# A change to a kernel

A Trainium2 kernel in raw Bass. Each change is traced through the code before it is run; then its result is given, and at the end why.

## The inputs

From the reference program:

~~~python
kernel_name = 'mk_macaron_d2_jaxref_r8_26ffb4'
~~~

The reference program's inputs, by name, type and shape:

~~~text
L0_attn_hidden_states: float32 [16, 256, 128]
L0_attn_attention_mask: int32 [4, 512]
L0_attn_Wq: float32 [128, 128]
L0_attn_bq: float32 [128]
L0_attn_Wqa: float32 [128, 128]
L0_attn_bqa: float32 [128]
L0_attn_Wk: float32 [128, 128]
L0_attn_bk: float32 [128]
L0_attn_Wka: float32 [128, 128]
L0_attn_bka: float32 [128]
L0_attn_Wv: float32 [128, 128]
L0_attn_bv: float32 [128]
L0_attn_gamma: float32 [128]
L0_attn_beta: float32 [128]
L0_ffn_gate_w: float32 [16, 128]
L0_ffn_w_gate_up: float32 [16, 128, 128]
L0_ffn_w_down: float32 [16, 64, 128]
L0_ffn_shared_w_gate: float32 [352, 128]
L0_ffn_shared_w_up: float32 [352, 128]
L0_ffn_shared_w_down: float32 [128, 352]
L0_ffn_shared_gate_w: float32 [1, 128]
L1_attn_Wq: float32 [128, 128]
L1_attn_bq: float32 [128]
L1_attn_Wk: float32 [128, 128]
L1_attn_bk: float32 [128]
L1_ffn_Wr1: float32 [64, 128]
L1_ffn_br1: float32 [64]
L1_ffn_Wr2: float32 [8, 64]
L1_ffn_br2: float32 [8]
L1_ffn_W1: float32 [8, 512, 128]
L1_ffn_b1: float32 [8, 512]
L1_ffn_W2: float32 [8, 128, 512]
L1_ffn_b2: float32 [8, 128]
~~~

## The kernel

This version passes the check below. Parts that the changes do not touch are left out, as marked.

~~~python
import math
from contextlib import ExitStack
import concourse.bass as bass
from concourse import mybir
ALU = mybir.AluOpType
ACT = mybir.ActivationFunctionType
F32 = mybir.dt.float32
F32R = mybir.dt.float32r
U32 = mybir.dt.uint32
AX_X = mybir.AxisListType.X
P = 128
D = 128
TILES = 4
GTOK = TILES * P
SEQ = 256
GROUPS = 8
E0, F0 = 16, 64
PAIRS = E0 // 2
# ... lines 19 to 21 left out
E1, H1 = 8, 512
CH1 = H1 // P
N1 = E1 * CH1
RING = 4
ALL = GROUPS * TILES
SLOTS = GTOK
TOKENS = GROUPS * GTOK
# ... lines 29 to 40 stand in the diff
BIG = 1.0e30
INV = float(D) ** -0.5
# ... lines 43 to 45 left out
W0_COLS = C_SD + len(SH_ROWS) * D
W0_PARTS = 4
# ... lines 48 to 58 stand in the diff
SMALL_COLS = 0
# ... lines 60 to 68 stand in the diff
    with ExitStack() as ctx:
        def sb(name, shape, dt=F32):
            return ctx.enter_context(nc.sbuf_tensor(name, shape, dt))
# ... lines 72 to 78 stand in the diff
                pass
            return high, sb(name + "_low", [P, cols], F32R), raw
        with nc.sbuf_tensor("staged", [P, STAGES, REC], F32R) as staged:
            pass
        w0h, w0l, w0raw = split_weights("w0", W0_COLS)
        with nc.sbuf_tensor("experts_raw", [P, E1, REC], F32) as experts_raw:
            pass
        experts = sb("experts", [P, E1, REC], F32R)
        work = sb("work", [P, 2, RING, GTOK])
        with nc.sbuf_tensor("attn", [P, 2, RING, GTOK], F32) as attn:
# ... lines 89 to 91 left out
        with nc.sbuf_tensor("ysb", [P, 2, BLOCKS, D], F32) as ysb:
            pass
        with nc.sbuf_tensor("sel_raw", [64, PAIRS + 2, P], F32) as sel_raw:
            pass
        sel = sb("sel", [64, PAIRS + 2, P], F32R)
        xn = sb("xn", [P, 2, TILES, D])
        xT = sb("xT", [P, 2, GTOK])
        xh, xl = sb("xh", [P, 2, GTOK], F32R), sb("xl", [P, 2, GTOK], F32R)
# ... lines 100 to 106 stand in the diff
        yT = sb("yT", [P, GTOK])
        hr = sb("hr", [65, GTOK])
        st = sb("st", [P, 2, TILES, 6])
        mv = sb("mv", [P, 2, TILES, 2])
# ... lines 111 to 117 stand in the diff
        hold = sb("hold", [P, 2])
        rt = sb("rt", [P, 8, TILES * (E0 + 1)])
        mx = sb("mx", [P, 8, TILES])
# ... lines 121 to 151 stand in the diff
        YB = [bank[3], bank[4]]
        Y0, CB, TB, RB = bank[4], bank[5], bank[6], bank[6]
# ... lines 154 to 162 stand in the diff
        s_raw1, s_raw2 = sem("s_w1_loaded"), sem("s_w2_loaded")
        s_w12h, s_w12l = sem("s_w12_high"), sem("s_w12_low")
        s_wh, s_wl = sem("s_weights_high"), sem("s_weights_low")
        s_mhalf, s_sel, s_hr1 = sem("s_minus_half"), sem("s_selectors"), sem("s_hr_ones")
        s_bhi, s_blo = sem("s_bias_rows_high"), sem("s_bias_rows_low")
        s_out = sem("s_out")
        s_ve, s_rstd, s_xn = sem("s_var_eps"), sem("s_rstd"), sem("s_xn")
        s_T, s_xh, s_xl = sem("s_xn_transposed"), sem("s_xT_high"), sem("s_xT_low")
        s_ct = sem("s_comb_transposed_copied")
        s_yT, s_xo = sem("s_yT"), sem("s_x_updated_by_ffn")
        s_oT = sem("s_out_transposed")
        r0 = {n: sem("s0_" + n) for n in ("chain", "logits", "d", "exp", "comb", "combT")}
# ... lines 175 to 189 stand in the diff
        m_up, m_he, m_hiA, m_hiD, m_lo, m_Y = (sem("m_" + n) for n in ("up", "gelu_f", "high_act", "high_dve", "low", "down"))
        m_ye, m_yT, m_yo = (sem("m_" + n) for n in ("y_biased", "y_transposed", "y_rows"))
        m_yb = [sem(f"m_y_loaded{p}") for p in (0, 1)]
        A0N = ("ln", "ln_of_1", "one", "two", "ve1", "rstd1", "ve2", "rstd2", "xn", "T", "hT", "q", "k", "qt", "v", "qT", "kT", "l1",
               "d1", "vc", "e1", "wq", "pool", "mixed", "l2", "mixt", "d2", "e2", "w2", "pk")
        a0 = {n: sem("a0_" + n) for n in A0N}
        A1N = ("ln", "ln_of_1", "one", "two", "ve1", "rstd1", "xn", "xnc", "T", "xT", "q", "k", "qT", "kT", "s", "nmax", "e", "a",
               "aT", "aTc", "o")
        a1 = {n: sem("a1_" + n) for n in A1N}
        block = ctx.enter_context(nc.Block())
        def tile_of(g, j):
            return X[:, bass.ds(g * TILES + j, 1), :]
        def group_of(g):
# ... lines 203 to 208 stand in the diff
            if k < PAIRS:
                return w[:, C_D + k * D:C_D + (k + 1) * D]
# ... lines 211 to 219 left out
        def rows(k):
            return P if k < PAIRS else SH_ROWS[k - PAIRS]
        class Chain:
            def __init__(self, eng, s, base, n=0):
                self.eng, self.s, self.base, self.n = eng, s, base, n
            def mark(self, ins):
                self.n += 1
                ins.then_inc(self.s, 1)
            def need(self):
                self.eng.wait_ge(self.s, self.base + self.n)
        def ffn_groups(eng, f, kind, occ, back, finish, then=None, to=None):
# ... lines 231 to 255 left out
        def _(sp):
            sp.dma_start(X[:, 0:TILES, :], x_dram[:, 0:TILES, :]).then_inc(s_x0, 16)
            sp.dma_start(small[:, 0:FIRST_SMALL], small_in[:, 0:FIRST_SMALL]).then_inc(s_small, 16)
            for n in range(W0_PARTS):
                part = slice(n * W0_PART, (n + 1) * W0_PART)
                sp.dma_start(w0raw[:, part], w0_in[:, part]).then_inc(s_raw[n], 16)
# ... lines 262 to 289 stand in the diff
                sp.dma_start(staged[:, t % STAGES, :].bitcast(F32), experts[:, bass.ds(e, 1), :].bitcast(F32))\
                    .then_inc(m_w[t % STAGES], 16)
            def load_y(u, g):
                q = GROUPS * u + g
                if g == 0:
                    for p in (0, 1):
                        done = (MOE_TILES * (u + 1) + 1 - p) // 2
# ... lines 297 to 311 stand in the diff
                    load_y(u, g)
                    if u and g >= 2:
# ... lines 314 to 316 left out
            sp.wait_ge(s_out, 16 * GROUPS)
        @block.gpsimd
        def _(pool):
# ... lines 320 to 323 left out
            def power(s_in, s_done, n, p):
                pool.wait_ge(s_in, n + 1)
                nc.gpsimd.tensor_tensor(rstd[:, p, :], ve[:, p, :], mhalf[:], ALU.pow).then_inc(s_done, 1)
# ... lines 327 to 350 left out
            def step0(n, p, second, norm):
                if norm and second:
                    power(a0["ve2"], a0["rstd2"], n + 1, 1 - p)
                for k in (0, 1):
                    pool.wait_ge(s_w12h, n * 2 + k + 1)
                    high, low = slice(2 * k * H1, (2 * k + 1) * H1), slice((2 * k + 1) * H1, (2 * k + 2) * H1)
                    one = bass.ds(n, 1)
                    nc.gpsimd.tensor_tensor(experts[:, one, low], experts_raw[:, one, low], experts[:, one, high].bitcast(F32),
                                            ALU.subtract).then_inc(s_w12l, 1)
                if norm:
                    if isinstance(n, int) and n == GROUPS - 2:
                        power(s_ve, s_rstd, GROUPS, 0)
                    else:
                        power(a0["ve1"], a0["rstd1"], n + 2, p)
            def step1(n, p, second, norm):
                if norm and second:
# ... lines 367 to 411 stand in the diff
            ffn_groups(pool, 1, 0, 1, ffn0, none)
# ... lines 413 to 418 left out
        def _(act):
            A = nc.scalar.activation
            def w0_high(n):
                part = slice(n * W0_PART, (n + 1) * W0_PART)
                act.wait_ge(s_raw[n], 16)
                A(w0h[:, part], w0raw[:, part], ACT.Copy).then_inc(s_wh, 1)
            def take_xT(m, p):
                act.wait_ge(s_T, m + 1)
                A(xT[:, p, :], TB[:], ACT.Copy)
                A(xh[:, p, :], TB[:], ACT.Copy).then_inc(s_xh, 1)
# ... lines 429 to 474 left out
            def route_rows(u):
                for g in range(GROUPS):
                    q, p = GROUPS * u + g, g % 2
                    act.wait_ge(m_T, q + 1)
                    A(xT[:, p, :], TB[:], ACT.Copy).then_inc(m_xT, 1)
                    act.wait_ge(m_hid, q + 1)
                    if q:
# ... lines 482 to 488 stand in the diff
                    t = MOE_TILES * u + i
                    act.wait_ge(m_gT, t + 1)
                    A(xh[:, t % 2, :], TB[:], ACT.Copy).then_inc(m_xh, 1)
# ... lines 492 to 517 left out
            def attn0():
# ... lines 519 to 525 left out
                def step(n, p, second, norm):
# ... lines 527 to 532 left out
                    for k in (0, 1):
                        high, low = slice(2 * k * H1, (2 * k + 1) * H1), slice((2 * k + 1) * H1, (2 * k + 2) * H1)
# ... lines 535 to 551 left out
            def attn1():
# ... lines 553 to 556 left out
                def step(n, p, second, norm):
# ... lines 558 to 560 left out
                    A(attn[:, 0, p, :], bank[p][:], ACT.Identity, bias=cst("bq1")).then_inc(a1["qT"], 1)
# ... lines 562 to 565 left out
                    act.wait_ge(a1["xn"], n + 1)
                    if not (isinstance(n, int) and n < 2):
                        act.wait_ge(a1["o"], n - 1)
                    A(t4(comb_bc[:, p, :]), xn[:, p], ACT.Copy).then_inc(a1["xnc"], 1)
# ... lines 570 to 576 left out
                        ahead1(n + 1, 1 - p)
# ... lines 578 to 585 stand in the diff
            ffn_groups(act, 1, 0, 1, back0, finish0)
# ... lines 587 to 590 left out
        def _(pe):
# ... lines 592 to 596 left out
            def transpose4(dst, src, n=P):
                for j in range(TILES):
                    last = nc.tensor.transpose(dst[0:n, j * P:(j + 1) * P], src(j), ident)
                return last
# ... lines 601 to 689 left out
            def start_a0(n, p):
                pe.wait_ge(a0["hT"], n + 1)
                MM(bank[p][:], cst("wq"), xT[:, p, :], start=True, stop=True).then_inc(a0["q"], 1)
            def keys(n, p):
                MM(bank[2 + p][:], cst("wk"), xT[:, p, :], start=True, stop=True).then_inc(a0["k"], 1)
            def start_a1(n, p):
                pe.wait_ge(a1["xT"], n + 1)
                MM(bank[2 + p][:], cst("wk1"), xT[:, p, :], start=True, stop=True).then_inc(a1["k"], 1)
                if not (isinstance(n, int) and n < 2):
                    pe.wait_ge(a1["two"], n - 1)
                MM(bank[p][:], cst("wq1"), xT[:, p, :], start=True, stop=True).then_inc(a1["q"], 1)
# ... lines 701 to 707 stand in the diff
                    pe.wait_ge(a0["hT"], 1)
                out_T(s_yT, r + 1)
            def route_rows(u):
                def front(g):
                    q, p = GROUPS * u + g, g % 2
# ... lines 713 to 719 stand in the diff
                    pe.wait_ge(m_xT, q + 1)
                    if q:
                        pe.wait_ge(m_ge, q)
                    MM(bank[7][0:64, :], cst("wr1"), xT[:, p, :], start=True, stop=True).then_inc(m_hid, 1)
# ... lines 724 to 733 left out
                    if q:
                        pe.wait_ge(m_pos, q)
# ... lines 736 to 745 left out
            def moe(u):
                pe.wait_ge(s_ones, 1)
# ... lines 748 to 757 stand in the diff
                    n = t * CH1 + c
# ... lines 759 to 798 left out
            def tok_major(dst, src, w, bias=None):
                if bias is not None:
                    row = brow[:, bias, :].unsqueeze(1).broadcast_to([64, TILES, D])
# ... lines 802 to 806 left out
            def attn0():
                tri0, tri1 = cst("tri0"), cst("tri1")
# ... lines 809 to 867 left out
            def attn1():
                def weights_T(n, p):
                    pe.wait_ge(a1["a"], n + 1)
                    for j in range(TILES):
                        for h in (0, 1):
                            at = (j % 2) * SEQ + h * P
# ... lines 874 to 914 left out
            pe.wait_ge(s_hr1, 1)
# ... lines 916 to 922 left out
        def _(dve):
            V = nc.vector
# ... lines 925 to 930 stand in the diff
                V.tensor_tensor(w0l[:, part], w0raw[:, part], w0h[:, part].bitcast(F32), ALU.subtract).then_inc(s_wl, 1)
# ... lines 932 to 934 left out
            def variance(ch, src, p):
# ... lines 936 to 943 left out
                ch.mark(last)
                yield
# ... lines 946 to 954 stand in the diff
                yield from variance(ch, lambda j: tile_of(g, j), p)
                plus_eps(p).then_inc(s_ve, 1)
            def norm_of(m, g, p):
                dve.wait_ge(s_rstd, m + 1)
                normed(lambda j: tile_of(g, j), p).then_inc(s_xn, 1)
            def split(m, p):
                dve.wait_ge(s_xh, m + 1)
                V.tensor_tensor(xl[:, p, :], TB[:], xh[:, p, :].bitcast(F32), ALU.subtract).then_inc(s_xl, 1)
            def tab(i, w):
                return rt[:, i, 0:TILES * w].rearrange("p (j e) -> p j e", j=TILES)
            def route_max(ch, s, r, E, w):
# ... lines 966 to 972 left out
                ins = V.tensor_tensor(tab(0, E), lg[:, :, 0:E], over(rmx[:, 0, :], E), ALU.subtract)
# ... lines 974 to 1046 left out
            def all_of(steps):
                for _ in steps:
                    pass
# ... lines 1050 to 1093 left out
                normed(lambda j: tile_of(n, j), p).then_inc(a1["xn"], 1)
# ... lines 1095 to 1140 left out
            def in_turns(*all_steps):
                left = list(all_steps)
# ... lines 1143 to 1214 left out
            def attn1():
# ... lines 1216 to 1241 left out
                def update(n, p):
                    dve.wait_ge(s["o"], n + 1)
                    V.tensor_tensor(group_of(n), group_of(n), t4(bank[p][:]), ALU.add).then_inc(s["two"], 1)
# ... lines 1245 to 1258 left out
            mch = Chain(dve, m_chain, 0)
            def then(ins):
                mch.mark(ins)
                mch.need()
            def route_rows(u):
                def head(g):
                    p = g % 2
                    for j in range(TILES):
                        last = V.bn_stats(st[:, p, j, :], tile_of(g, j))
                    then(last)
                    for j in range(TILES):
                        last = V.bn_aggr(mv[:, p, j, :], st[:, p, j, :])
                    then(last)
# ... lines 1272 to 1282 stand in the diff
                    for j in range(TILES):
                        last = V.max(top[:, g * TILES + j, :], bank[5][:, j * 32:j * 32 + E1])
                    then(last)
# ... lines 1286 to 1291 stand in the diff
                                         top_f[:].unsqueeze(2).broadcast_to([P, 2 * TILES, E1]), ALU.is_equal))
                    ins = V.tensor_tensor(mask[:, p], chosen[:, :, 0, :], chosen[:, :, 1, :], ALU.add)
# ... lines 1294 to 1296 left out
                    V.tensor_tensor(so_far[:, g + 1, :], so_far[:, g, :], in_group[:], ALU.add).then_inc(m_sofar, 1)
                    dve.wait_ge(m_sofar, q + 1)
                def place(g):
                    q = GROUPS * u + g
                    dve.wait_ge(m_rank, q + 1)
# ... lines 1302 to 1342 stand in the diff
                tile_list(u)
                shares(u)
                def low_x(i):
                    t = MOE_TILES * u + i
                    dve.wait_ge(m_xh, t + 1)
                    V.tensor_tensor(xl[:, t % 2, :], TB[:], xh[:, t % 2, :].bitcast(F32), ALU.subtract).then_inc(m_xl, 1)
                def rows_out(i):
                    t = MOE_TILES * u + i
                    dve.wait_ge(m_yT, t + 1)
# ... lines 1352 to 1359 stand in the diff
                    t = MOE_TILES * u + i
                    n = t * CH1 + c
# ... lines 1362 to 1364 left out
                        dve.wait_ge(m_hiA, t * NA + HI_BY_ACT.index(c) + 1)
                    else:
# ... lines 1367 to 1396 stand in the diff
            ffn_groups(dve, 1, 0, 1, back0, finish)
# ... lines 1398 to 1401 left out
def kernel(**inputs):
# ... lines 1403 to 1425 left out
    wr2 = np.concatenate([a["L1_ffn_Wr2"].T, a["L1_ffn_br2"][None, :]], axis=0)
    parts = {
# ... lines 1428 to 1441 left out
        "iota": np.broadcast_to(np.tile(np.arange(E1), 2 * TILES), (P, 2 * TILES * E1)),
        "region": np.broadcast_to(np.tile(np.arange(E1) * TOKENS, TILES), (P, TILES * E1)),
# ... lines 1444 to 1449 stand in the diff
    shared_down = np.zeros((len(SH_ROWS) * P, D), np.float32)
    shared_down[:SHARED] = a["L0_ffn_shared_w_down"].T
# ... lines 1452 to 1456 left out
    ], axis=1)
    w1 = a["L1_ffn_W1"].transpose(2, 0, 1).reshape(D, -1)
    w2 = a["L1_ffn_W2"].transpose(0, 2, 1).reshape(E1 * CH1, P, D).transpose(1, 0, 2).reshape(P, -1)
# ... lines 1460 to 1471 stand in the diff
    args.append(nc.dram_tensor("out", arrays["x"].shape, F32, kind="ExternalOutput").ap())
    program(nc, *args)
    r = run(nc, [arrays], core_ids=[0])
    return r.results[0]["out"]
~~~

## The check

Each version is built for the chip and then run in the instruction-level simulator with its race detector on. The run must end, and the outputs must be finite and agree with the reference within bounds. A version can fail by a data race, a semaphore race, a deadlock, NaN or inf, wrong values, a read of memory that it has not written, or a refusal by the build. The simulator fills memory that was never written with NaN and refuses most reads of bytes that still belong to an earlier tile. The race detector takes semaphore waits and drains, with what follows from them, as order. Queue order serves between TensorE's matmuls and transposes, except in the row-tile case below; on another engine it does not order a compute instruction's write after an earlier compute instruction's read, whatever the distance. It also counts as data races, when nothing orders them, two engines on one PSUM bank and 32-partition quadrant, reads included; two matmuls from different row tiles of one tiling mode into one bank and quadrant; and two Pool instructions in which different Q7 cores both read or both write the same 16 partitions, the cores being counted from each operand's start partition. A wait on an engine's compute instruction covers its earlier compute instructions. Most reads of SBUF or PSUM bytes last written under another tensor's name are refused, padding included.

## Change 1, to the kernel above

~~~diff
--- before.py
+++ after.py
@@ -29,12 +29,13 @@
 MOE_TILES = (2 * TOKENS + E1 * (SLOTS - 1)) // SLOTS
 BLOCKS = SLOTS // P
 STAGES = 4
-IDX_RING = 8
-XG_RING = 4
+XG_RING = 3
+ROW_RING = 3
+ROW = D + 4
 REC = 4 * H1 + 8
 B1_AT, B2_AT = 4 * H1, 4 * H1 + CH1
-TAB_ROWS = (E1 + 1) * TOKENS
-Y_ROWS = 2 * TOKENS + TAB_ROWS
+SLOT_ROWS = (E1 + 1) * TOKENS
+Y_ROWS = 2 * TOKENS + 2 * SLOTS
 LO = 32
 HI_BY_ACT = (1, 3)
 EPS = 1e-5
@@ -48,11 +49,10 @@
 W0_PART = W0_COLS // W0_PARTS
 SMALL = [
     ("ident", P), ("gate0", E0 + 1), ("tie", TILES * E0),
-    ("wr1", 64), ("wr2", E1), ("br1", 1), ("gamma", 1), ("beta", 1),
-    ("bq", 1), ("bk", 1), ("wq", D), ("wqa", D), ("wk", D), ("wka", D), ("wv", D), ("bqa_row", D),
-    ("bka_row", D), ("bv_row", D), ("wq1", D), ("wk1", D), ("bq1", 1), ("bk1", 1), ("tri0", SEQ),
-    ("tri1", P), ("before", P), ("iota", 2 * TILES * E1), ("region", TILES * E1), ("upto", E1 * E1),
-    ("first_of", MOE_TILES * E1), ("quarter_of", MOE_TILES),
+    ("wr1", 64), ("wr2", E1), ("br1", 1), ("wq1", D), ("wk1", D), ("bq1", 1), ("bk1", 1), ("before", P), ("iota", 2 * TILES * E1), ("region", TILES * E1), ("upto", E1 * E1),
+    ("first_of", MOE_TILES * E1), ("quarter_of", MOE_TILES), ("slot", BLOCKS), ("spare", MOE_TILES * BLOCKS),
+    ("gamma", 1), ("beta", 1), ("bq", 1), ("bk", 1), ("wq", D), ("wqa", D), ("wk", D), ("wka", D), ("wv", D),
+    ("bqa_row", D), ("bka_row", D), ("bv_row", D), ("tri0", SEQ), ("tri1", P),
 ]
 FIRST_SMALL = P + E0 + 1 + TILES * E0
 SMALL_AT = {}
@@ -60,9 +60,9 @@
 for _n, _w in SMALL:
     SMALL_AT[_n] = (SMALL_COLS, _w)
     SMALL_COLS += _w
-def program(nc, x_in, small_in, sel_in, w0_in, w1_in, w2_in, bias_in, ids_in, empty_in, out):
-    tables = [nc.dram_tensor(f"slots{u}", (TAB_ROWS // BLOCKS, 2 * BLOCKS), U32) for u in (0, 1)]
-    normed_rows = nc.dram_tensor("normed_rows", (TOKENS, D), F32)
+ATTN0_AT = SMALL_AT["gamma"][0]
+def program(nc, x_in, small_in, sel_in, w0_in, w1_in, w2_in, bias_in, ids_in, out):
+    slot_rows = nc.dram_tensor("slot_rows", (SLOT_ROWS // BLOCKS, BLOCKS * ROW), F32)
     y_rows = nc.dram_tensor("y_rows", (Y_ROWS, D), F32)
     x_dram = x_in.rearrange("a (b p) d -> p (a b) d", p=P)
     out_dram = out.rearrange("a (b p) d -> p (a b) d", p=P)
@@ -72,7 +72,38 @@
         def sem(name):
             return ctx.enter_context(nc.semaphore(name))
         X = sb("x_sb", [P, GROUPS * TILES, D])
-        small = sb("small_sb", [P, SMALL_COLS])
+        small = sb("small_sb", [P, ATTN0_AT])
+        with ExitStack() as over_attn0:
+            def rsb(name, shape, dt=F32):
+                return over_attn0.enter_context(nc.sbuf_tensor(name, shape, dt))
+            to_row = rsb("to_row", [P, 4, BLOCKS], U32)
+            to_f = rsb("to_f", [P, 2, BLOCKS])
+            dn = rsb("dn", [P, 2, E1])
+            left = rsb("left", [P, 2, MOE_TILES])
+            live = rsb("live", [P, 3, MOE_TILES, BLOCKS])
+            pos = rsb("pos", [P, ROW_RING, TILES, 2], U32)
+            top = rsb("top", [P, ALL, E1])
+            top_at = rsb("top_at", [P, TILES, E1], U32)
+            top_f = rsb("top_f", [P, 2 * TILES])
+            chosen = rsb("chosen", [P, TILES, 2, E1])
+            mask = rsb("mask", [P, 2, TILES, E1])
+            rank = rsb("rank", [P, TILES, E1])
+            at = rsb("at", [P, TILES, 2, E1])
+            pos_f = rsb("pos_f", [P, TILES, 2])
+            in_group = rsb("in_group", [P, E1])
+            below = rsb("below", [P, ALL, E1])
+            esum = rsb("esum", [P, 2, ALL])
+            share = rsb("share", [P, 2, ALL])
+            n_int = rsb("n_int", [P, 2, E1], U32)
+            upto_t = rsb("upto_t", [P, E1, E1])
+            cum = rsb("cum", [P, 2, E1])
+            past = rsb("past", [P, MOE_TILES, E1])
+            skip = rsb("skip", [P, MOE_TILES, E1])
+            tile_f = rsb("tile_f", [P, 3, MOE_TILES])
+            tile_u = rsb("tile_u", [P, 2, MOE_TILES], U32)
+        small0 = sb("attn0_sb", [P, SMALL_COLS - ATTN0_AT])
+        brow = sb("brow", [64, 3, D], F32R)
+        spill = sb("spill", [P, 96])
         def split_weights(name, cols):
             high = sb(name + "_high", [P, cols], F32R)
             with nc.sbuf_tensor(name + "_raw", [P, cols], F32) as raw:
@@ -100,7 +131,7 @@
         with nc.sbuf_tensor("ysT", [P, 2, SLOTS], F32) as ysT:
             pass
         combT = sb("combT", [64, 2, GTOK], F32R)
-        with nc.sbuf_tensor("xg", [P, XG_RING, BLOCKS, D], F32) as xg:
+        with nc.sbuf_tensor("xg", [P, XG_RING, BLOCKS, ROW], F32) as xg:
             pass
         comb_bc = sb("comb_bc", [P, 2, GTOK])
         term = sb("term", [P, 2, GTOK])
@@ -111,7 +142,6 @@
         ve = sb("ve", [P, 2, TILES])
         rstd = sb("rstd", [P, 2, TILES])
         mhalf = sb("mhalf", [P, TILES])
-        brow = sb("brow", [64, 3, D], F32R)
         euler = sb("euler", [P, TILES * E1])
         gates = sb("gates", [P, 3, 2 * TILES])
         cm = sb("cm", [P, TILES, P], F32R)
@@ -121,31 +151,11 @@
         rmx = sb("rmx", [P, 8, TILES])
         rsum = sb("rsum", [P, 2, TILES])
         rinv = sb("rinv", [P, 2, TILES])
-        ids = sb("ids", [P, ALL, 2, 2], U32)
-        idx = sb("idx", [P, IDX_RING, 2 * BLOCKS], U32)
-        pos = sb("pos", [P, ALL, 2], U32)
+        ids = sb("ids", [P, ALL], U32)
+        row = sb("row", [P, ROW_RING, TILES, ROW])
+        n_next = sb("n_next", [P, E1 + 1])
         ones = sb("ones", [P, P])
-        top = sb("top", [P, ALL, E1])
-        top_at = sb("top_at", [P, TILES, E1], U32)
-        top_f = sb("top_f", [P, 2 * TILES])
-        chosen = sb("chosen", [P, TILES, 2, E1])
-        mask = sb("mask", [P, 2, TILES, E1])
-        rank = sb("rank", [P, TILES, E1])
-        at = sb("at", [P, TILES, 2, E1])
-        pos_f = sb("pos_f", [P, TILES, 2])
-        in_group = sb("in_group", [P, E1])
         so_far = sb("so_far", [P, GROUPS + 1, E1])
-        below = sb("below", [P, ALL, E1])
-        expd = sb("expd", [P, ALL, E1])
-        esum = sb("esum", [P, 2, ALL])
-        share = sb("share", [P, 2, ALL])
-        n_int = sb("n_int", [P, 2, E1], U32)
-        upto_t = sb("upto_t", [P, E1, E1])
-        cum = sb("cum", [P, 2, E1])
-        past = sb("past", [P, MOE_TILES, E1])
-        skip = sb("skip", [P, MOE_TILES, E1])
-        tile_f = sb("tile_f", [P, 2, MOE_TILES])
-        tile_u = sb("tile_u", [P, 2, MOE_TILES], U32)
         bank = [ctx.enter_context(nc.psum_tensor(f"bank{i}", [P, GTOK], F32)) for i in range(8)]
         GATE, UP = bank[0:2], bank[2:4]
         RINGB = [bank[0], bank[1], bank[2], bank[7]]
@@ -154,9 +164,11 @@
         CB2 = [bank[5], bank[7]]
         def cst(name, rows=P):
             a, w = SMALL_AT[name]
+            if a >= ATTN0_AT:
+                return small0[0:rows, a - ATTN0_AT:a - ATTN0_AT + w]
             return small[0:rows, a:a + w]
         ident = cst("ident")
-        B_ROWS = SMALL_AT["bqa_row"][0]
+        B_ROWS = SMALL_AT["bqa_row"][0] - ATTN0_AT
         s_small, s_small2, s_sel_raw = sem("s_first_small_loaded"), sem("s_small_loaded"), sem("s_sel_loaded")
         s_x0, s_x1 = sem("s_first_x_loaded"), sem("s_x_loaded")
         s_raw = [sem(f"s_w0_raw{n}_loaded") for n in range(W0_PARTS)]
@@ -175,15 +187,13 @@
         s_up, s_silu, s_t, s_u, s_uh, s_ul, s_dn = (sem("s0_" + n) for n in ("up", "silu", "gated", "scaled", "high", "low", "down"))
         s_gate, s_cb = sem("s0_gate"), sem("s0_comb_bc")
         s_ids, s_tail, s_ones = sem("s_ids_loaded"), sem("s_expert_biases_loaded"), sem("s_ones")
-        s_empty = sem("s_tables_empty")
         m_chain, m_x = sem("m_chain"), sem("m_x_updated")
         m_ve, m_rstd, m_xn, m_T, m_xT = (sem("m_" + n) for n in ("var_eps", "rstd", "xn", "transposed", "xT"))
         m_hid, m_ge, m_lg, m_mask, m_rank, m_pos = (sem("m_" + n) for n in ("hidden", "gelu_r", "logits", "mask", "rank", "pos"))
-        m_st = [sem(f"m_xn_stored{p}") for p in (0, 1)]
-        m_tab = [sem(f"m_table{u}_written") for u in (0, 1)]
+        m_rows = [sem(f"m_rows_sent{b}") for b in range(ROW_RING)]
+        m_ids, m_live, m_to = sem("m_row_ids"), sem("m_live_slots"), sem("m_result_rows")
         m_sofar, m_cnt, m_tile, m_below, m_exp = (sem("m_" + n) for n in ("so_far", "counts", "tile_list", "below", "exp"))
         m_w = [sem(f"m_staged{b}") for b in range(STAGES)]
-        m_ix = [sem(f"m_idx{b}") for b in range(IDX_RING)]
         m_xg = [sem(f"m_gathered{b}") for b in range(XG_RING)]
         m_sc = [sem(f"m_scattered{p}") for p in (0, 1)]
         m_gT, m_xh, m_xl = (sem("m_" + n) for n in ("gathered_T", "xg_high", "xg_low"))
@@ -203,6 +213,8 @@
             return X[:, bass.ts(g, TILES), :]
         def t4(ap):
             return ap.rearrange("p (j d) -> p j d", j=TILES)
+        def y_pair(p):
+            return work[:, 1, 2 * p:2 * p + 2, :].rearrange("p a (b k d) -> p (a b) (k d)", k=2, d=D)
         def over(col, n):
             return col.unsqueeze(2).broadcast_to([P, TILES, n])
         def down_w(w, k):
@@ -262,28 +274,26 @@
                 if n == 1:
                     sp.dma_start(sel_raw[:], sel_in).then_inc(s_sel_raw, 16)
             sp.dma_start(X[:, TILES:, :], x_dram[:, TILES:, :]).then_inc(s_x1, 16)
-            sp.dma_start(small[:, FIRST_SMALL:], small_in[:, FIRST_SMALL:]).then_inc(s_small2, 16)
+            sp.dma_start(small[:, FIRST_SMALL:], small_in[:, FIRST_SMALL:ATTN0_AT]).then_inc(s_small2, 16)
+            sp.dma_start(small0[:], small_in[:, ATTN0_AT:]).then_inc(s_small2, 16)
             sp.dma_start(experts_raw[:, :, H1:2 * H1], w1_in.rearrange("p (e c) -> p e c", e=E1)).then_inc(s_raw1, 16)
             sp.dma_start(experts_raw[:, :, 3 * H1:4 * H1], w2_in.rearrange("p (e c) -> p e c", e=E1)).then_inc(s_raw2, 16)
             sp.dma_start(experts[:, :, 4 * H1:].bitcast(F32), bias_in).then_inc(s_tail, 16)
-            sp.dma_start(ids[:].rearrange("p a s c -> p (a s c)"), ids_in).then_inc(s_ids, 16)
-            for table in tables:
-                sp.dma_start(table[:], empty_in).then_inc(s_empty, 16)
-            def store_rows(u, g):
-                q = GROUPS * u + g
-                sp.wait_ge(m_xn, q + 1)
-                rows_of = normed_rows[g * GTOK:(g + 1) * GTOK, :].rearrange("(j p) d -> p j d", p=P)
-                sp.dma_start(rows_of, xn[:, g % 2]).then_inc(m_st[g % 2], 16)
+            sp.dma_start(ids[:], ids_in).then_inc(s_ids, 16)
             def stage(u, i):
                 t = MOE_TILES * u + i
                 if i == 0:
                     sp.wait_ge(m_tile, u + 1)
-                    sp.wait_ge(m_tab[u], 16 * 2 * ALL)
                     sp.wait_ge(s_tail, 16)
-                row = sp.value_load(tile_u[0:1, 0, i:i + 1], min_val=0, max_val=TAB_ROWS // BLOCKS - P)
-                if t >= IDX_RING:
-                    sp.wait_ge(m_sc[t % 2], 16 * BLOCKS * ((t - IDX_RING) // 2 + 1))
-                sp.dma_start(idx[:, t % IDX_RING, :], tables[u][bass.ds(row, P), :]).then_inc(m_ix[t % IDX_RING], 16)
+                    for b in range(ROW_RING):
+                        groups = len(range(b, GROUPS * (u + 1), ROW_RING))
+                        sp.wait_ge(m_rows[b], 16 * 2 * TILES * groups)
+                at_row = sp.value_load(tile_u[0:1, 0, i:i + 1], min_val=0, max_val=SLOT_ROWS // BLOCKS - P)
+                if t >= XG_RING:
+                    sp.wait_ge(m_gT, t - XG_RING + 1)
+                    sp.wait_ge(m_to, t - XG_RING + 1)
+                sp.dma_start(xg[:, t % XG_RING].rearrange("p b d -> p (b d)"), slot_rows[bass.ds(at_row, P), :])\
+                    .then_inc(m_xg[t % XG_RING], 16)
                 e = sp.value_load(tile_u[0:1, 1, i:i + 1], min_val=0, max_val=E1 - 1)
                 if t >= STAGES:
                     sp.wait_ge(m_ye, t - STAGES + 1)
@@ -297,15 +307,12 @@
                         sp.wait_ge(m_sc[p], 16 * BLOCKS * done)
                 if g >= 2:
                     sp.wait_ge(m_x, q - 1)
-                for k in (0, 1):
-                    src = y_rows[k * TOKENS + g * GTOK:k * TOKENS + (g + 1) * GTOK, :].rearrange("(j p) d -> p j d", p=P)
-                    sp.dma_start(t4(work[:, 1, 2 * (g % 2) + k, :]), src).then_inc(m_yb[g % 2], 16)
+                src = y_rows[2 * g * GTOK:2 * (g + 1) * GTOK, :].rearrange("(j p k) d -> p j (k d)", p=P, k=2)
+                sp.dma_start(y_pair(g % 2), src).then_inc(m_yb[g % 2], 16)
             def store_out(g):
                 sp.wait_ge(m_x, GROUPS + g + 1)
                 sp.dma_start(out_dram[:, g * TILES:(g + 1) * TILES, :], group_of(g)).then_inc(s_out, 16)
             for u in (0, 1):
-                for g in range(GROUPS):
-                    store_rows(u, g)
                 for i in range(MOE_TILES):
                     stage(u, i)
                 for g in range(GROUPS):
@@ -367,45 +374,29 @@
                     power(a1["ve1"], a1["rstd1"], n + 1, 1 - p)
             front0(0, 0, 0, 0)
             def route_rows(u):
+                to = slot_rows[:].rearrange("a (b c) -> (a b) c", c=ROW)
                 power(m_ve, m_rstd, GROUPS * u, 0)
+                power(m_ve, m_rstd, GROUPS * u + 1, 1)
                 for g in range(GROUPS):
                     q = GROUPS * u + g
-                    if g + 1 < GROUPS:
-                        power(m_ve, m_rstd, q + 1, 1 - g % 2)
-                    if q == 0:
-                        pool.wait_ge(s_ids, 16)
-                        pool.wait_ge(s_empty, 32)
+                    if g + 2 < GROUPS:
+                        power(m_ve, m_rstd, q + 2, g % 2)
+                    pool.wait_ge(m_ids, q + 1)
                     pool.wait_ge(m_pos, q + 1)
-                    rows_of = tables[u][:].rearrange("a (b c) -> (a b) c", c=2)
-                    for j in range(g * TILES, (g + 1) * TILES):
+                    for j in range(TILES):
                         for k in (0, 1):
-                            nc.gpsimd.indirect_dma_start(rows_of, bass.IndirectOffsetOnAxis(pos[:, j, k:k + 1], 0),
-                                                         ids[:, j, k, :], None).then_inc(m_tab[u], 16)
-            def gather(u, i):
-                t = MOE_TILES * u + i
-                if i == 0:
-                    for p in (0, 1):
-                        pool.wait_ge(m_st[p], 16 * (GROUPS // 2) * (u + 1))
-                pool.wait_ge(m_ix[t % IDX_RING], 16 * (t // IDX_RING + 1))
-                if t >= XG_RING:
-                    pool.wait_ge(m_gT, t - XG_RING + 1)
-                for b in range(BLOCKS):
-                    nc.gpsimd.indirect_dma_start(xg[:, t % XG_RING, b, :], None, normed_rows[:],
-                                                 bass.IndirectOffsetOnAxis(idx[:, t % IDX_RING, 2 * b:2 * b + 1], 0))\
-                        .then_inc(m_xg[t % XG_RING], 16)
+                            nc.gpsimd.indirect_dma_start(to, bass.IndirectOffsetOnAxis(pos[:, q % ROW_RING, j, k:k + 1], 0),
+                                                         row[:, q % ROW_RING, j, :], None).then_inc(m_rows[q % ROW_RING], 16)
             def scatter(u, i):
                 t = MOE_TILES * u + i
+                pool.wait_ge(m_to, t + 1)
                 pool.wait_ge(m_yo, t + 1)
                 for b in range(BLOCKS):
-                    nc.gpsimd.indirect_dma_start(y_rows[:], bass.IndirectOffsetOnAxis(idx[:, t % IDX_RING, 2 * b + 1:2 * b + 2], 0),
+                    nc.gpsimd.indirect_dma_start(y_rows[:], bass.IndirectOffsetOnAxis(to_row[:, t % 4, b:b + 1], 0),
                                                  ysb[:, t % 2, b, :], None).then_inc(m_sc[t % 2], 16)
             def moe(u):
                 route_rows(u)
-                for i in range(XG_RING - 1):
-                    gather(u, i)
                 for i in range(MOE_TILES):
-                    if i + XG_RING - 1 < MOE_TILES:
-                        gather(u, i + XG_RING - 1)
                     scatter(u, i)
             ffn_groups(pool, 0, 0, 0, ffn0, none, to=0)
             attn_groups(pool, step0, lambda n, p: route_exp(GROUPS))
@@ -482,7 +473,7 @@
                         act.wait_ge(m_lg, q)
                     A(hr[0:64, :], bank[7][0:64, :], ACT.Gelu, bias=cst("br1", 64)).then_inc(m_ge, 1)
                 act.wait_ge(m_below, u + 1)
-                A(expd[:], below[:], ACT.Exp).then_inc(m_exp, 1)
+                A(below[:], below[:], ACT.Exp).then_inc(m_exp, 1)
             def moe(u):
                 route_rows(u)
                 def high_x(i):
@@ -578,8 +569,8 @@
                 ahead1(0, 0)
                 attn_groups(act, step, transposed)
             front0(0, 0, 0, 0)
-            act.wait_ge(s_small2, 16)
-            A(brow[:].rearrange("p b d -> p (b d)"), small[0:64, B_ROWS:B_ROWS + 3 * D], ACT.Copy).then_inc(s_bhi, 1)
+            act.wait_ge(s_small2, 32)
+            A(brow[:].rearrange("p b d -> p (b d)"), small0[0:64, B_ROWS:B_ROWS + 3 * D], ACT.Copy).then_inc(s_bhi, 1)
             act.wait_ge(s_hr1, 1)
             ffn_groups(act, 0, 0, 0, back0, finish0, to=0)
             attn0()
@@ -701,7 +692,7 @@
             def finish0(m, r, g):
                 down0(r, g % 2, N0 - 1)
                 if m == GROUPS - 1:
-                    pe.wait_ge(s_small2, 16)
+                    pe.wait_ge(s_small2, 32)
                     pe.wait_ge(s_blo, 1)
                     start_a0(0, 0)
                     keys(0, 0)
@@ -713,7 +704,7 @@
                     pe.wait_ge(m_xn, q + 1)
                     if q:
                         pe.wait_ge(m_xT, q)
-                    transpose4(TB, lambda j: xn[:, p, j, :]).then_inc(m_T, 1)
+                    transpose4(TB, lambda j: row[:, q % ROW_RING, j, 0:D]).then_inc(m_T, 1)
                 front(0)
                 for g in range(GROUPS):
                     q, p = GROUPS * u + g, g % 2
@@ -748,10 +739,10 @@
                 route_rows(u)
                 def gathered_T(i):
                     t = MOE_TILES * u + i
-                    pe.wait_ge(m_xg[t % XG_RING], 16 * BLOCKS * (t // XG_RING + 1))
+                    pe.wait_ge(m_xg[t % XG_RING], 16 * (t // XG_RING + 1))
                     if t:
                         pe.wait_ge(m_xl, t)
-                    transpose4(TB, lambda b: xg[:, t % XG_RING, b, :]).then_inc(m_gT, 1)
+                    transpose4(TB, lambda b: xg[:, t % XG_RING, b, 0:D]).then_inc(m_gT, 1)
                 def up(k):
                     i, c = divmod(k, CH1)
                     t = MOE_TILES * u + i
@@ -925,6 +916,8 @@
             V.memset(hr[64:65, :], 1.0).then_inc(s_hr1, 1)
             V.memset(cm[:].bitcast(F32), 0.0).then_inc(s_xo, 1)
             V.memset(so_far[:, 0, :], 0.0).then_inc(s_hr1, 1)
+            V.memset(n_next[:, E1:], 0.0).then_inc(s_hr1, 1)
+            V.memset(row[:, :, :, D:], 0.0).then_inc(s_hr1, 1)
             def w0_low(n):
                 part = slice(n * W0_PART, (n + 1) * W0_PART)
                 dve.wait_ge(s_wh, n + 1)
@@ -946,9 +939,10 @@
                 ch.need()
             def plus_eps(p):
                 return V.tensor_scalar(ve[:, p, :], mv[:, p, :, 1], EPS, None, ALU.add)
-            def normed(src, p):
+            def normed(src, p, to=None):
+                to = xn[:, p] if to is None else to
                 for j in range(TILES):
-                    last = V.tensor_scalar(xn[:, p, j:j + 1, :], src(j), mv[:, p, j, 0:1], rstd[:, p, j:j + 1],
+                    last = V.tensor_scalar(to[:, j:j + 1, 0:D], src(j), mv[:, p, j, 0:1], rstd[:, p, j:j + 1],
                                            ALU.subtract, ALU.mult)
                 return last
             def stats(ch, m, g, p):
@@ -1272,11 +1266,12 @@
                     plus_eps(p).then_inc(m_ve, 1)
                 def norm(g):
                     q, p = GROUPS * u + g, g % 2
+                    b = q % ROW_RING
                     dve.wait_ge(m_rstd, q + 1)
-                    if q >= 2:
-                        dve.wait_ge(m_st[p], 16 * (q // 2))
-                        dve.wait_ge(m_T, q - 1)
-                    normed(lambda j: tile_of(g, j), p).then_inc(m_xn, 1)
+                    if q >= ROW_RING:
+                        dve.wait_ge(m_rows[b], 16 * 2 * TILES * (q // ROW_RING))
+                        dve.wait_ge(m_T, q - ROW_RING + 1)
+                    normed(lambda j: tile_of(g, j), p, row[:, b]).then_inc(m_xn, 1)
                 def choose(g):
                     q, p = GROUPS * u + g, g % 2
                     dve.wait_ge(m_lg, q + 1)
@@ -1286,6 +1281,8 @@
                     for j in range(TILES):
                         last = V.max_index(top_at[:, j, :], top[:, g * TILES + j, :], bank[5][:, j * 32:j * 32 + E1])
                     then(last)
+                    V.tensor_copy(row[:, q % ROW_RING, :, D].bitcast(U32), ids[:, g * TILES:(g + 1) * TILES])
+                    V.tensor_copy(row[:, q % ROW_RING, :, D + 1].bitcast(U32), top_at[:, :, 0]).then_inc(m_ids, 1)
                     then(V.tensor_copy(top_f[:].rearrange("p (j k) -> p j k", j=TILES), top_at[:, :, 0:2]))
                     iota = cst("iota").rearrange("p (n e) -> p n e", e=E1)
                     then(V.tensor_tensor(chosen[:].rearrange("p j k e -> p (j k) e"), iota,
@@ -1302,41 +1299,60 @@
                     then(V.tensor_tensor(rank[:].rearrange("p j e -> p (j e)"), bank[4][:, 0:TILES * E1], cst("region"), ALU.add))
                     then(V.tensor_tensor(at[:], chosen[:], rank[:].unsqueeze(2).broadcast_to([P, TILES, 2, E1]), ALU.mult))
                     then(V.tensor_reduce(pos_f[:], at[:], AX_X, ALU.add))
-                    V.tensor_copy(pos[:, g * TILES:(g + 1) * TILES, :], pos_f[:]).then_inc(m_pos, 1)
+                    V.tensor_copy(pos[:, q % ROW_RING], pos_f[:]).then_inc(m_pos, 1)
                 if u == 0:
                     dve.wait_ge(s_xo, 1 + 2 * GROUPS)
+                    dve.wait_ge(s_ids, 16)
                 head(0)
+                head(1)
                 norm(0)
                 for g in range(GROUPS):
                     if g + 1 < GROUPS:
-                        head(g + 1)
                         norm(g + 1)
+                    if g + 2 < GROUPS:
+                        head(g + 2)
                     choose(g)
                     place(g)
             def tile_list(u):
                 dve.wait_ge(m_cnt, u + 1)
+                V.tensor_copy(n_next[:, 0:E1], bank[7][:, 0:E1])
                 then(V.tensor_scalar(n_int[:, 0, :], bank[7][:, 0:E1], float(SLOTS - 1), None, ALU.add))
                 then(V.tensor_scalar(n_int[:, 1, :], n_int[:, 0, :], 0xFFFFFFFF - (SLOTS - 1), None, ALU.bitwise_and))
                 then(V.tensor_tensor(upto_t[:], cst("upto").rearrange("p (a b) -> p a b", a=E1),
                                      n_int[:, 1, :].unsqueeze(1).broadcast_to([P, E1, E1]), ALU.mult))
                 then(V.tensor_reduce(cum[:, 0, :], upto_t[:], AX_X, ALU.add))
                 V.tensor_scalar(cum[:, 1, :], n_int[:, 1, :], -1.0, float(TOKENS), ALU.mult, ALU.add)
-                then(V.tensor_tensor(past[:], cst("first_of").rearrange("p (i e) -> p i e", e=E1),
-                                     cum[:, 0, :].unsqueeze(1).broadcast_to([P, MOE_TILES, E1]), ALU.is_ge))
+                first_of = cst("first_of").rearrange("p (i e) -> p i e", e=E1)
+                def over_tiles(ap):
+                    return ap.unsqueeze(1).broadcast_to([P, MOE_TILES, E1])
+                then(V.tensor_tensor(past[:], first_of, over_tiles(cum[:, 0, :]), ALU.is_ge))
                 V.tensor_reduce(tile_f[:, 0, :], past[:], AX_X, ALU.add)
-                then(V.tensor_tensor(skip[:], past[:], cum[:, 1, :].unsqueeze(1).broadcast_to([P, MOE_TILES, E1]), ALU.mult))
+                then(V.tensor_tensor(skip[:], past[:], over_tiles(cum[:, 1, :]), ALU.mult))
                 then(V.tensor_reduce(tile_f[:, 1, :], skip[:], AX_X, ALU.add))
                 V.tensor_scalar(tile_u[:, 1, :], tile_f[:, 0, :], float(E1 - 1), None, ALU.min)
                 V.scalar_tensor_tensor(tile_u[:, 0, :], tile_f[:, 1, :], 1.0 / BLOCKS, cst("quarter_of"), ALU.mult,
                                        ALU.add).then_inc(m_tile, 1)
+                then(V.tensor_tensor(dn[:, 0, :], n_next[:, 1:], n_next[:, 0:E1], ALU.subtract))
+                then(V.tensor_tensor(dn[:, 1, :], dn[:, 0, :], n_int[:, 1, :], ALU.add))
+                then(V.tensor_tensor(skip[:], past[:], over_tiles(dn[:, 1, :]), ALU.mult))
+                then(V.tensor_reduce(left[:, 0, :], skip[:], AX_X, ALU.add))
+                then(V.tensor_scalar(left[:, 1, :], left[:, 0, :], n_next[:, 0:1], None, ALU.add))
+                then(V.scalar_tensor_tensor(left[:, 0, :], first_of[:, :, 0], -1.0, left[:, 1, :], ALU.mult, ALU.add))
+                slot = cst("slot").unsqueeze(1).broadcast_to([P, MOE_TILES, BLOCKS])
+                left_of = left[:, 0, :].unsqueeze(2).broadcast_to([P, MOE_TILES, BLOCKS])
+                spare = cst("spare").rearrange("p (i b) -> p i b", b=BLOCKS)
+                then(V.tensor_tensor(live[:, 0], slot, left_of, ALU.is_lt))
+                V.tensor_scalar(live[:, 1], live[:, 0], -1.0, None, ALU.mult)
+                V.scalar_tensor_tensor(live[:, 2], live[:, 0], 0.0, spare, ALU.is_equal, ALU.mult).then_inc(m_live, 1)
+                dve.wait_ge(m_live, u + 1)
             def shares(u):
                 V.tensor_tensor(below[:], top[:], top[:, :, 0].unsqueeze(2).broadcast_to([P, ALL, E1]),
                                 ALU.subtract).then_inc(m_below, 1)
                 dve.wait_ge(m_exp, u + 1)
-                then(V.tensor_reduce(esum[:, 0, :], expd[:], AX_X, ALU.add))
+                then(V.tensor_reduce(esum[:, 0, :], below[:], AX_X, ALU.add))
                 then(V.reciprocal(esum[:, 1, :], esum[:, 0, :]))
                 for k in (0, 1):
-                    last = V.scalar_tensor_tensor(share[:, k, :], expd[:, :, k], 0.5, esum[:, 1, :], ALU.mult, ALU.mult)
+                    last = V.scalar_tensor_tensor(share[:, k, :], below[:, :, k], 0.5, esum[:, 1, :], ALU.mult, ALU.mult)
                 then(last)
             def moe(u):
                 route_rows(u)
@@ -1352,8 +1368,24 @@
                     if t >= 2:
                         dve.wait_ge(m_sc[t % 2], 16 * BLOCKS * (t // 2))
                     V.tensor_scalar(ysb[:, t % 2].rearrange("p b d -> p (b d)"), bank[5][:], 1.0, None, ALU.mult).then_inc(m_yo, 1)
+                def result_rows(i):
+                    t = MOE_TILES * u + i
+                    tail = xg[:, t % XG_RING, :, D:D + 2].bitcast(U32)
+                    dve.wait_ge(m_xg[t % XG_RING], 16 * (t // XG_RING + 1))
+                    if t >= 4:
+                        dve.wait_ge(m_sc[t % 2], 16 * BLOCKS * (t // 2 - 1))
+                    mch.mark(V.scalar_tensor_tensor(to_f[:, 0, :], tail[:, :, 1], tile_f[:, 0, i:i + 1], tail[:, :, 0],
+                                                    ALU.is_equal, ALU.subtract))
+                    yield
+                    mch.need()
+                    mch.mark(V.tensor_tensor(to_f[:, 1, :], to_f[:, 0, :], live[:, 1, i, :], ALU.mult))
+                    yield
+                    mch.need()
+                    V.tensor_tensor(to_row[:, t % 4, :], to_f[:, 1, :], live[:, 2, i, :], ALU.add).then_inc(m_to, 1)
                 low_x(0)
+                all_of(result_rows(0))
                 low_x(1)
+                all_of(result_rows(1))
                 NA, ND = len(HI_BY_ACT), CH1 - len(HI_BY_ACT)
                 for k in range(MOE_TILES * CH1):
                     i, c = divmod(k, CH1)
@@ -1367,30 +1399,32 @@
                         V.tensor_scalar(h, he, 1.0, None, ALU.mult).then_inc(m_hiD, 1)
                         dve.wait_ge(m_hiD, t * ND + c // 2 + 1)
                     V.tensor_tensor(l, he, h.bitcast(F32), ALU.subtract).then_inc(m_lo, 1)
-                    if c == 0 and 1 <= i < MOE_TILES - 1:
-                        low_x(i + 1)
+                    if 1 <= i < MOE_TILES - 1:
+                        if c == 0:
+                            low_x(i + 1)
+                            targets = result_rows(i + 1)
+                        next(targets, None)
                     if c == 3 and i:
                         rows_out(i - 1)
                 rows_out(MOE_TILES - 1)
                 for g in range(GROUPS):
                     q = GROUPS * u + g
-                    dve.wait_ge(m_yb[g % 2], 16 * 2 * (q // 2 + 1))
+                    dve.wait_ge(m_yb[g % 2], 16 * (q // 2 + 1))
+                    y = y_pair(g % 2)
                     for j in range(TILES):
                         T = g * TILES + j
-                        y = lambda k: work[:, 1, 2 * (g % 2) + k, j * D:(j + 1) * D]
-                        mch.mark(V.scalar_tensor_tensor(X[:, T, :], y(0), share[:, 0, T:T + 1], X[:, T, :], ALU.mult, ALU.add))
+                        mch.mark(V.scalar_tensor_tensor(X[:, T, :], y[:, j, 0:D], share[:, 0, T:T + 1], X[:, T, :], ALU.mult, ALU.add))
                     mch.need()
                     for j in range(TILES):
                         T = g * TILES + j
-                        y = lambda k: work[:, 1, 2 * (g % 2) + k, j * D:(j + 1) * D]
-                        last = V.scalar_tensor_tensor(X[:, T, :], y(1), share[:, 1, T:T + 1], X[:, T, :], ALU.mult, ALU.add)
+                        last = V.scalar_tensor_tensor(X[:, T, :], y[:, j, D:], share[:, 1, T:T + 1], X[:, T, :], ALU.mult, ALU.add)
                     last.then_inc(m_x, 1)
                 dve.wait_ge(m_x, GROUPS * (u + 1))
             front0(0, 0, 0, 0)
-            dve.wait_ge(s_small2, 16)
+            dve.wait_ge(s_small2, 32)
             dve.wait_ge(s_bhi, 1)
             low = brow[LO:, :, :].rearrange("p b d -> p (b d)")
-            V.tensor_tensor(low, small[LO:64, B_ROWS:B_ROWS + 3 * D], low.bitcast(F32), ALU.subtract).then_inc(s_blo, 1)
+            V.tensor_tensor(low, small0[LO:64, B_ROWS:B_ROWS + 3 * D], low.bitcast(F32), ALU.subtract).then_inc(s_blo, 1)
             ffn_groups(dve, 0, 0, 0, back0, finish, to=0)
             dve.wait_ge(s_xo, 1 + GROUPS)
             attn0()
@@ -1444,6 +1478,9 @@
         "upto": np.broadcast_to(np.tril(np.ones((E1, E1))).reshape(-1), (P, E1 * E1)),
         "first_of": np.broadcast_to(np.repeat(np.arange(MOE_TILES) * SLOTS, E1), (P, MOE_TILES * E1)),
         "quarter_of": np.broadcast_to(np.arange(MOE_TILES) * (SLOTS // BLOCKS), (P, MOE_TILES)),
+        "slot": np.arange(SLOTS).reshape(P, BLOCKS),
+        "spare": 2 * TOKENS + np.tile(np.arange(SLOTS).reshape(P, BLOCKS), MOE_TILES)
+                 + np.repeat(np.arange(MOE_TILES) % 2 * SLOTS, BLOCKS)[None, :],
     }
     small = np.concatenate([np.asarray(parts[n], np.float32) for n, _ in SMALL], axis=1)
     gu = a["L0_ffn_w_gate_up"]
@@ -1460,12 +1497,9 @@
     biases = np.zeros((P, E1, 8), np.float32)
     biases[:, :, 0:CH1] = a["L1_ffn_b1"].reshape(E1, CH1, P).transpose(2, 0, 1)
     biases[:, :, CH1] = a["L1_ffn_b2"].T
-    token = np.arange(TOKENS).reshape(ALL, P).T
-    ids = np.stack([np.stack([token, token + k * TOKENS], axis=-1) for k in (0, 1)], axis=2).astype(np.uint32)
-    empty = np.zeros((TAB_ROWS // BLOCKS, BLOCKS, 2), np.uint32)
-    empty[:, :, 1] = 2 * TOKENS + np.arange(TAB_ROWS).reshape(-1, BLOCKS)
+    ids = (2 * np.arange(TOKENS).reshape(ALL, P).T + 1).astype(np.uint32)
     arrays = {"x": a["L0_attn_hidden_states"], "small_all": small, "sel_of": sel0, "w0_all": w0, "w1_all": w1, "w2_all": w2,
-              "biases_of": biases, "ids_of": ids.reshape(P, -1), "empty_of": empty.reshape(-1, 2 * BLOCKS)}
+              "biases_of": biases, "ids_of": ids}
     arrays = {k: np.ascontiguousarray(v) for k, v in arrays.items()}
     nc = bacc.Bacc("TRN2", target_bir_lowering=False, num_devices=1)
     args = [nc.dram_tensor(n, v.shape, mb.dt.from_np(v.dtype), kind="ExternalInput").ap() for n, v in arrays.items()]
~~~

### Trace

1. The hunks, in order.
- Constants: `XG_RING` 4→3, `ROW_RING = 3`, `ROW = D + 4` = 132. `SLOT_ROWS` = 9·4096, `Y_ROWS` = 8192 + 1024.
- `SMALL` is reordered and split at `gamma`; `slot` and `spare` are added.
- DRAM: one `slot_rows` replaces two tables, `normed_rows` and `empty_in`.
- SBUF: routing tensors lie over `small0`, `brow`, `spill`. `xg` becomes [P,3,4,132]; `row`, `n_next` and a smaller `ids` are new.
- Semaphores: `m_rows`, `m_ids`, `m_live`, `m_to` in; `m_st`, `m_tab`, `m_ix`, `s_empty` out. `s_small2` now reaches 32.
- SP: `stage` loads `xg` directly; `load_y` uses one DMA. Pool: `gather` gone, scatter by `to_row`.
- ACT: exp in place in `below`. PE: transposes from `row` and `xg[..., 0:D]`.
- DVE: new memsets, `norm` into `row`, ids and first expert into `row`, `live`, `result_rows`.

2. Does the overlay spill into `w0_high`? With `MOE_TILES` = 12280//512 = 23, the bytes per partition in order are 64+32+64+184+1104+96+1024+128+32+256+256+128+256+32+32+1024+256+256+64+256+64+736+736+276+184 = 7540. Rounded per tensor to 32 bytes: +8, +16, +12, +8 = 7584. Above them: `small0` has 4+640+384+256+128 = 1412 columns, 5648 bytes (5664 rounded), `brow` 1536, `spill` 384: 7568 or 7584. Both ways it fits.

3. Do overlay writes race with attention-0 readers? The first one is `V.max(top...)`, after `m_lg`. PE's logits follow PE's earlier reads, and `m_ge` covers ACT's. DVE's own reads are behind `dve.wait_ge(s_xo, 1 + 2 * GROUPS)`. The moved constants are the `wq`/`tri`/`gamma` family; `attn1` shows `wq1`, `wk1`, `bq1`, which remain in `small`. Other uses are in left-out lines.

4. Load counts: two DMAs increment `s_small2`, and the printed ACT, PE and DVE waits all ask for 32. `ids` is waited for with `dve.wait_ge(s_ids, 16)`.

5. Routing order. DVE runs head0, head1, norm0; then for g=0 norm1, head2, choose0, place0. Pool runs power0, power1; at g=0 power2 (needs `m_ve` 3, from head2), then sends group 0. At g=2, norm3 needs `m_rstd` 4 (Pool g=1, after head3) and `m_rows[0] >= 128`, group 0's eight DMAs. At g=5 Pool does power7; at g=6 and 7 none. No cycle appears.

6. Buffers there. head(g+2) rewrites `mv[:, p]` after norm(g) has read it; `then(last)` after `bn_stats` waits on a later DVE instruction, so it covers that read. Pool rewrites `rstd[:, p]` after `m_ve` from head(g+2), after norm(g). `ve[:, p]` was read by the power whose `m_rstd` norm(g) awaited.

7. `row` and `pos` rings: q=3 waits for `16*2*TILES*(q//ROW_RING)` = 128 and `m_T >= 1`; q=15 in slot 0 waits for 640, five earlier groups. Columns D and D+1 and `pos` are written later, behind that wait. Columns D+2 and D+3 come from the initial memset, which `m_ids` covers for the DMA. `max_index` is finished by `then(last)` before `top_at` is copied.

8. SP totals: u=0 has 3, 3, 2 groups per slot, so 384, 384, 256; u=1 counts all 16 groups cumulatively. Every send has landed before `slot_rows` is read. Writes for u=1 come after u=0's loads were consumed through `m_xg`, the results and `m_x`.

9. `xg` is 6336 bytes over `comb_bc` plus `term` (8192). Its load waits on `m_tile` and `m_rows`, after the FFN and attention users. Reuse at t=3 waits for `m_gT >= 1` and `m_to >= 1`, the two readers. One DMA per slot is in flight, so `16 * (t // XG_RING + 1)` is exact. The weight wait at t=4 is only `m_ye >= 1`, so staging runs ahead.

10. Live counts. For expert e the sum telescopes to n[e] − (first − slots before e); for e=8 the memset zero gives 0 + cum − first ≤ 0, so nothing is live. `first_of[:, :, 0]` is the tile's first slot. Dependent steps go through `then`, and `m_live` closes the last.

11. Result rows. Tail holds 2t+1 and the first expert. Equal: 1−(2t+1) = −2t; otherwise −(2t+1); times −live gives 2t or 2t+1. `load_y` reads `(j p k)`, k=2, which agrees with `y[:, j, 0:D]` for the first choice. The generator takes c=0, 1, 2 on tile i+1, while tiles 0 and 1 run ahead. `to_row[t % 4]` waits at t=4 for 64 on `m_sc[0]`, scatter 0; scatter 2 cannot have been issued before `rows_out(2)` saw that full 64. Spare rows alternate by i parity and, within a round, repeat only after the same wait.

12. Suspicion: padding slots of `slot_rows` are never written in u=0, now that `empty_in` is gone. A partly filled tile, or one in the ninth region, loads NaN into `xg`. Index arithmetic: `tail` is bitcast to U32, so NaN bits become a finite integer, and multiplication by live 0 leaves `spare`. No index goes out of bounds.

13. Data path: if `transpose4` moves values, a NaN slot stays one column through up, gelu and down, then becomes one row sent to a spare row. `load_y` reads only rows 0 to 8191, all live. If the transpose were arithmetic with the identity, NaN·0 would spoil live slots of the same block. The Trainium skill, on PSUM, says transposes write the input dtype uncast; on TensorE it also gives the formula with the identity. Transpose mode as data movement is the likelier reading, and the check asks finiteness of outputs.

14. Remaining: `y_pair` merges to [P,4,256] and one DMA increments `m_yb` by 16, matched by `16 * (q // 2 + 1)`. The extra read of `bank[7]` precedes the existing one. In-place exp is elementwise, and DVE reads it after `m_exp`.

15. No order, space or count fault was found. The riskiest access is the load of unwritten `slot_rows` slots; indices are closed by `ALU.mult` with `live[:, 1, i, :]`, data by the scatter to spare rows. The forecast is a pass, with NaN through the transpose as the main remaining risk.

Verdict before the run: it passes the check (chance of passing: 64 in 100).

### Result

The version produced NaN or inf.

~~~text
NonfiniteError: slot_rows has 16632 nan elements, 24.609375%
~~~

## Trying a fix

Step 12 found it: without `empty_in`, padding slots stay unwritten. The message counts 16632 = 126 · 132 NaN elements in a `stage` read of 128 · 528 elements (24.609375%), so the load itself is refused. Every slot needs finite bytes before `route_rows` sends; `w1_in` can supply them.

~~~diff
--- before.py
+++ after.py
@@ -188,4 +188,6 @@
         s_gate, s_cb = sem("s0_gate"), sem("s0_comb_bc")
         s_ids, s_tail, s_ones = sem("s_ids_loaded"), sem("s_expert_biases_loaded"), sem("s_ones")
+        s_filled = sem("s_slot_rows_filled")
+        FILLS = SLOT_ROWS // (BLOCKS * P)
         m_chain, m_x = sem("m_chain"), sem("m_x_updated")
         m_ve, m_rstd, m_xn, m_T, m_xT = (sem("m_" + n) for n in ("var_eps", "rstd", "xn", "transposed", "xT"))
@@ -281,4 +283,6 @@
             sp.dma_start(experts[:, :, 4 * H1:].bitcast(F32), bias_in).then_inc(s_tail, 16)
             sp.dma_start(ids[:], ids_in).then_inc(s_ids, 16)
+            for n in range(FILLS):
+                sp.dma_start(slot_rows[n * P:(n + 1) * P, :], w1_in[:, 0:BLOCKS * ROW]).then_inc(s_filled, 16)
             def stage(u, i):
                 t = MOE_TILES * u + i
@@ -382,4 +386,6 @@
                     if g + 2 < GROUPS:
                         power(m_ve, m_rstd, q + 2, g % 2)
+                    if q == 0:
+                        pool.wait_ge(s_filled, 16 * FILLS)
                     pool.wait_ge(m_ids, q + 1)
                     pool.wait_ge(m_pos, q + 1)
~~~

72 fills of 128 · 528 elements cover all 9216 rows of `slot_rows`. Pool waits for 16 · 72 = 1152 before its first send, and `stage` waits for those sends, so fills precede every row write and load. Padding holds finite weights; `live` still cancels their tails. No SBUF is added. The remaining risk is a fault in `result_rows`, the scatter or the second round, which the early stop hid. Chance of passing: 80 in 100.

The patched version passed the check.

The run confirms that filling `slot_rows` before the first send removes the refused read, and that nothing hidden behind it fails this check; the patched version was not run on a chip. The patch cures the fault. Pool's first send now also waits for 72 copies. An initial fill returns, and it is larger than the dropped one: 9216 · 528 elements, where the two tables took 2 · 9216 · 8. "Every slot needs finite bytes" is too wide: only slots in loaded tiles do.

## Why change 1 failed

The deciding rule comes from the check: memory never written holds NaN, and a read of it can fail the version. The run shows that the source of a DMA counts as such a read, whatever later becomes of the data.

Before the change `empty_in` filled both tables. A padding entry held row 0, so the gather fetched a finite row of `normed_rows`. On a chip the unfilled slots would hold stale bytes, whose results go to `spare` rows; harm there is unclear (not run).

The trace in hindsight. Step 13 went wrong. Step 12 had found the place: "padding slots of `slot_rows` are never written in u=0". Step 13 then followed the NaN through the data path and closed with "the check asks finiteness of outputs". That narrows the check, which also lists a read of memory that the version has not written. The load is itself such a read, whatever the transpose does later.

The printed `stage` line reads 512 slots at once, while the removed `empty_in` loop had no successor. Those two facts decided it before any argument about `live` or `spare`. Step 15 repeated the error by letting `ALU.mult` and the spare rows close the access.

The recounts hold: 7584 bytes in step 2, and 128 and 640 in step 7. The patched version left those buffers and counts as they were, and it passed.

To carry over. When a change drops the initial fill of a DRAM table and later loads whole blocks of it, check that every slot of each loaded block has been written before the load. In this check, masking or discarding the padding afterwards does not excuse the read.
